# A change to a kernel

A Trainium2 kernel in Tile. Each change is traced through the code before it is run; then its result is given, and at the end why.

## The inputs

From the reference program:

~~~python
kernel_name = 'mk_gnn_resnorm_d1_gnn_r8_8e77fd'
~~~

The reference program's inputs, by name, type and shape:

~~~text
x: float32 [12500, 128]
src: int32 [412500]
dst: int32 [412500]
edge_attr_64: float32 [412500, 64]
L0_gnn_Wn: float32 [128, 128]
L0_gnn_bn: float32 [128]
L0_gnn_Wq: float32 [128, 128]
L0_gnn_bq: float32 [128]
L0_gnn_Wk: float32 [128, 128]
L0_gnn_bk: float32 [128]
L0_gnn_Wv: float32 [128, 128]
L0_gnn_bv: float32 [128]
L0_gnn_We: float32 [64, 128]
L0_gnn_be: float32 [128]
L0_gnn_A1: float32 [384, 128]
L0_gnn_b1: float32 [128]
L0_gnn_A2: float32 [128, 8]
L0_gnn_b2: float32 [8]
L0_gnn_gamma: float32 [128]
L0_gnn_beta: float32 [128]
~~~

## The kernel

This version passes the check below. Parts that the changes do not touch are left out, as marked.

~~~python
from contextlib import ExitStack
import numpy as np
import concourse.bass as bass
import concourse.tile as tile
from concourse import bass_isa, mybir
from concourse._compat import with_exitstack
from concourse.masks import make_identity
FP = mybir.dt.float32
BF = mybir.dt.bfloat16
I32 = mybir.dt.int32
U8 = mybir.dt.uint8
AF = mybir.ActivationFunctionType
ALU = mybir.AluOpType
AX = mybir.AxisListType
PSUM = bass.MemoryType.PSUM
DRAM = bass.MemoryType.DRAM
P = 128
D = 128
DE = 64
H = 8
EPS = 1e-5
SLOPE = 0.2
NB = 7
GT = 8
CG = 4
BLKS = 6
XA = 3
SPAN = 42
NP = 6
CUTS = 0, 0.1266, 0.2804, 0.4615, 0.6427, 0.8238, 1
TABS = 2
WIDTH = 14
HOLD = 7
LATE = 3
R = 4
WR = 260
CH = 52
FIRST = 39
# ... lines 39 to 43 left out
        def means(g0, g1):
            return [
                (min(e, g1 * GT * P) - g0 * GT * P) * max(0, -(-(n - b) // nb)) / n
                for b in range(nb)
            ]
        self.tiles = [
            max(-(-int(np.ceil(m + 4.4 * m**0.5)) // P) for m in means(*part))
            for part in self.parts
        ]
# ... lines 53 to 65 left out
    def bounds(self):
        out = []
        first = np.arange(self.nb + 1) * self.cap
        for p in range(NP):
            lo = first + np.array(self.lo[p] + [0]) if p < TABS else first
            end = first + np.array([self.tiles[p] * P] * self.nb + [self.trash])
            out.append(np.stack([first, lo, end]))
        return np.array(out, np.float32)
def general(
    ctx, tc, n_edges, x, xT, src, dst, ea, pack, rows_b, A2, b2, gamma, beta, out,
):
# ... lines 77 to 79 left out
    T = src.shape[1]
    G = T // GT
    HALF = GT * P // 2
    const = ctx.enter_context(tc.tile_pool(name="gconst", bufs=1))
    dram = ctx.enter_context(tc.tile_pool(name="gdram", bufs=1, space=DRAM))
    tq = dram.tile([rows, D], FP, name="tq")
    tk = dram.tile([rows, D], FP, name="tk")
    tv = dram.tile([rows, D], FP, name="tv")
    acc = [dram.tile([rows + P, D], FP, name=f"acc{r}") for r in range(R)]
    srcI = const.tile([P, T], I32)
    nc.sync.dma_start(out=srcI, in_=src)
    nc.vector.tensor_scalar(srcI, srcI, rows - 1, None, op0=ALU.min)
    dstI = const.tile([P, T], I32)
    nc.sync.dma_start(out=dstI, in_=dst)
    ident = const.tile([P, P], FP)
    make_identity(nc, ident)
    below = const.tile([P, P], FP)
# ... lines 97 to 101 left out
    spare = const.tile([P, 1], FP)
    nc.gpsimd.iota(spare, pattern=[[0, 1]], base=rows, channel_multiplier=1,
                   allow_small_or_imprecise_dtypes=True)
    eps = const.tile([P, 1], FP)
    nc.vector.memset(eps, EPS)
    def row_bcast(ap, n, name):
        t = const.tile([P, n], FP, name=name)
        nc.scalar.dma_start(out=t, in_=ap.to_broadcast([P, n]))
        return t
# ... lines 111 to 113 left out
    A2s = const.tile([D, H], FP)
    nc.scalar.dma_start(out=A2s, in_=A2)
    We2 = const.tile([P, 2, D], FP)
    with tc.tile_pool(name="gprep", bufs=1) as prep, tc.tile_pool(
        name="gnodes", bufs=3
    ) as nodes, tc.tile_pool(name="gpprep", bufs=1, space=PSUM) as pprep, tc.tile_pool(
        name="gpnode", bufs=4, space=PSUM
    ) as pnode:
        zero = prep.tile([P, (nb + 1) * D], FP)
# ... lines 123 to 130 left out
        banks = [pprep.tile([P, 2 * D], FP, name=name) for name in ("pw", "pe", "pb")]
# ... lines 132 to 136 left out
        for g in range(nb // NB):
            xt = nodes.tile([D, NB, P], FP)
            nc.sync.dma_start(out=xt, in_=xT[:, g * NB : (g + 1) * NB, :])
            ns = nodes.tile([P, 4, NB, D], FP)
            for j in range(NB):
                pn = pnode.tile([P, 4 * D], FP)
# ... lines 143 to 153 left out
    srcF = const.tile([P, T], FP)
    nc.vector.tensor_copy(srcF, srcI)
    toSpare = const.tile([P, T], FP)
    nc.vector.tensor_scalar(toSpare, srcF, -1.0, spare, op0=ALU.mult, op1=ALU.add)
    def gather(to, table, idx, t):
        nc.gpsimd.indirect_dma_start(
            out=to, out_offset=None, in_=table[:, :],
            in_offset=bass.IndirectOffsetOnAxis(ap=idx[:, t : t + 1], axis=0),
        )
    S = const.tile([P, T], FP)
    with tc.tile_pool(name="gea", bufs=3) as eap, tc.tile_pool(
        name="ggath", bufs=3
    ) as gp, tc.tile_pool(name="ghid", bufs=4) as hp, tc.tile_pool(
        name="gph", bufs=5, space=PSUM
    ) as php, tc.tile_pool(name="gpsc", bufs=2, space=PSUM) as pscp:
        for c0 in range(0, G, CG):
            ng = min(CG, G - c0)
            nt = ng * GT
            eat = eap.tile([P, CG, HALF], FP)
            nc.sync.dma_start(out=eat[:, :ng, :], in_=ea[:, c0 : c0 + ng, :])
            psc = pscp.tile([P, CG * GT, H], FP)
            for gi in range(ng):
                t0 = (c0 + gi) * GT
                qg = gp.tile([P, GT, D], FP)
                kg = gp.tile([P, GT, D], FP)
# ... lines 179 to 181 left out
                for h in range(2):
                    ph = php.tile([D, HALF], FP)
# ... lines 184 to 190 left out
                    low = hp.tile([D, HALF], FP)
                    nc.scalar.activation(low, ph, AF.Copy, scale=SLOPE)
                    hm = hp.tile([D, HALF], FP)
# ... lines 194 to 199 left out
            z = hp.tile([P, CG * GT, H], FP)
# ... lines 201 to 204 left out
            zl = hp.tile([P, CG * GT, H], FP)
# ... lines 206 to 217 left out
    mx = const.tile([P, 1], FP)
    nc.vector.tensor_reduce(mx, S, AX.X, ALU.max)
    mxa = const.tile([P, 1], FP)
    nc.gpsimd.partition_all_reduce(mxa, mx, P, bass_isa.ReduceOp.max)
    nmx = const.tile([P, 1], FP)
    nc.vector.tensor_scalar(nmx, mxa, -1.0 / H, None, op0=ALU.mult)
    sm = const.tile([P, 1], FP)
    nc.scalar.activation(S, S, AF.Exp, bias=nmx, scale=1.0 / H, accum_out=sm)
    sma = const.tile([P, 1], FP)
    nc.gpsimd.partition_all_reduce(sma, sm, P, bass_isa.ReduceOp.add)
    rs = const.tile([P, 1], FP)
    nc.vector.reciprocal(rs, sma)
    nc.vector.tensor_scalar(S, S, rs, None, op0=ALU.mult)
    with tc.tile_pool(name="gvg", bufs=3) as vp, tc.tile_pool(
        name="gsel", bufs=2 * GT + 2
    ) as sp, tc.tile_pool(name="gscr", bufs=2) as scrp, tc.tile_pool(
        name="gidx", bufs=3
    ) as ip, tc.tile_pool(name="gso", bufs=3) as op_, tc.tile_pool(
        name="gpT", bufs=4, space=PSUM
    ) as pTp, tc.tile_pool(name="gpo", bufs=4, space=PSUM) as pop:
        def front(g):
            vg = vp.tile([P, GT, D], FP)
            for i in range(GT):
                gather(vg[:, i, :], tv, dstI, g * GT + i)
            cnt = ip.tile([P, GT], FP)
            sels = []
            for q in range(GT // 4):
                pT = pTp.tile([P, 4, P], FP)
# ... lines 246 to 250 left out
                for i in range(4):
                    j = q * 4 + i
                    t = g * GT + j
                    sel = sp.tile([P, P], FP)
# ... lines 255 to 258 left out
                    scr = scrp.tile([P, P], FP)
# ... lines 260 to 265 left out
            mv = ip.tile([P, GT], FP)
            nc.vector.scalar_tensor_tensor(
                mv, cnt, 1.0, toSpare[:, cols], op0=ALU.min, op1=ALU.mult
            )
            idx = ip.tile([P, GT], I32)
            nc.vector.tensor_tensor(idx, mv, srcF[:, cols], op=ALU.add)
            return vg, sels, idx
        def back(g, vg, sels, idx):
            so = op_.tile([P, GT, D], FP)
            for q in range(GT // 4):
                po = pop.tile([P, 4, D], FP)
# ... lines 277 to 294 left out
    with tc.tile_pool(name="gfin", bufs=2) as fp, tc.tile_pool(name="gst", bufs=4) as stp:
        for g in range(nb // NB):
            bl = slice(g * NB, (g + 1) * NB)
            xs = fp.tile([P, NB, D], FP)
            nc.scalar.dma_start(out=xs, in_=x[:, bl, :])
            parts = fp.tile([P, R, NB, D], FP)
            for r in range(R):
                nc.sync.dma_start(
                    out=parts[:, r, :, :],
                    in_=acc[r][:rows, :].rearrange("(p b) d -> p b d", p=P)[:, bl, :],
                )
            y = fp.tile([P, NB, D], FP)
            nc.vector.tensor_add(y, parts[:, 0, :, :], parts[:, 1, :, :])
            y2 = fp.tile([P, NB, D], FP)
            nc.gpsimd.tensor_add(y2, parts[:, 2, :, :], parts[:, 3, :, :])
            nc.vector.tensor_add(y, y, y2)
            two_norms(nc, fp, stp, y, xs, gamma_b, beta_b, eps, out[:, bl, :])
def load_weights(nc, prep, pack, rows_b):
    pk = prep.tile([D, pack.shape[1] + 2 * D], FP, name="pk")
    bias = prep.tile([P, 5, D], FP, name="bias")
    cut = 7 * D
    nc.sync.dma_start(out=pk[:, 2 * D : 2 * D + cut], in_=pack[:, :cut])
    nc.scalar.dma_start(
        out=bias[:, 2:5, :].rearrange("p s d -> p (s d)"), in_=rows_b.to_broadcast([P, 3 * D])
    )
    nc.scalar.dma_start(out=pk[:, 2 * D + cut :], in_=pack[:, cut:])
    nc.vector.memset(bias[:, 1, :], 0.0)
    return pk, bias
def first_layer(nc, banks, pk, bias):
    W = pk[:, : 4 * D].rearrange("k (s d) -> k s d", s=4)
# ... lines 325 to 341 left out
def two_norms(nc, fp, stp, y, xs, gamma_b, beta_b, eps, out, norms=None):
    def stats(y):
        mv = stp.tile([P, NB, 2], FP)
        for j in range(NB):
            st = stp.tile([P, 6], FP)
            nc.vector.bn_stats(st, y[:, j, :])
            nc.vector.bn_aggr(mv[:, j, :], st)
        sd = stp.tile([P, NB], FP)
        nc.scalar.activation(sd, mv[:, :, 1], AF.Sqrt, bias=eps)
        rstd = stp.tile([P, NB], FP)
        nc.vector.reciprocal(rstd, sd)
        return mv, rstd
    def normed(to, y, mv, rstd):
        if norms is not None:
            off = stp.tile([P, NB], FP)
            nc.vector.scalar_tensor_tensor(
                off, mv[:, :, 0], -1.0, rstd, op0=ALU.mult, op1=ALU.mult
            )
            for j in range(NB):
# ... lines 361 to 365 left out
        for j in range(NB):
            nc.vector.tensor_scalar(
                to[:, j, :], y[:, j, :], mv[:, j, 0:1], rstd[:, j : j + 1],
                op0=ALU.subtract, op1=ALU.mult,
            )
    def wide(b):
        return b.rearrange("p (o d) -> p o d", o=1).to_broadcast([P, NB, D])
    n1 = fp.tile([P, NB, D], FP)
# ... lines 374 to 377 left out
    o = fp.tile([P, NB, D], FP)
# ... lines 379 to 383 left out
):
    nc = tc.nc
    nb = plan.nb
    T = src.shape[1]
    G = T // GT
    NBK = nb + 1
    EG = GT * P
    const = ctx.enter_context(tc.tile_pool(name="const", bufs=1))
    dram = ctx.enter_context(tc.tile_pool(name="dram", bufs=1, space=DRAM))
    qtab = dram.tile([P, nb, 3 * D], BF, name="qtab")
    kvtab = dram.tile([nb * P, 6 * D], BF, name="kvtab")
    htab = dram.tile([P, nb, D], FP, name="htab")
    xtab = dram.tile([P, nb, D], FP, name="xtab")
    atab = [dram.tile([P, nb, D], FP, name=f"atab{p}") for p in range(NP)]
    rtab = [dram.tile([plan.rows, WR], FP, name=f"rtab{k}") for k in range(TABS)]
    dtab = dram.tile([G, EG], U8, name="dtab")
    stab = dram.tile([G, 1], I32, name="stab")
    ident = const.tile([P, P], FP)
    make_identity(nc, ident)
    identB = const.tile([P, P], BF)
    nc.vector.tensor_copy(identB, ident)
    iotaE = const.tile([P, P, 4], BF)
    nc.gpsimd.iota(iotaE, pattern=[[1, P], [0, 4]], base=0, channel_multiplier=0,
                   allow_small_or_imprecise_dtypes=True)
    iotaP = const.tile([P, 1], FP)
    nc.gpsimd.iota(iotaP, pattern=[[0, 1]], base=0, channel_multiplier=1,
                   allow_small_or_imprecise_dtypes=True)
    eps = const.tile([P, 1], FP)
# ... lines 412 to 416 left out
    zeros = dram.tile([P, fmax, WR], FP, name="zeros")
    empty = None
    def empties(pool):
        nonlocal empty
        empty = pool.tile([P, fmax, WR], FP, name="empty")
        nc.gpsimd.memset(empty, 0.0)
        nc.sync.dma_start(out=zeros, in_=empty)
    def fill(k, n):
        b, top = 0, plan.tiles[k]
        while b < nb:
            m = 1
            while m < n and b + m < nb and plan.fill[k][b + m] == plan.fill[k][b]:
                m += 1
            a = plan.cap // P - plan.fill[k][b]
            if a < top:
                yield b, m, a, top - a
            b += m
    def fill_top(k, n):
        top, most = plan.tiles[k], plan.cap // P
        if top < most:
            for b in range(0, nb, n):
                yield b, min(n, nb - b), top, most - top
# ... lines 439 to 451 left out
    WeS = const.tile([P, D], FP)
    TM = max(min(2, WIDTH // t) * t for t in plan.tiles)
    work = ctx.enter_context(ExitStack())
    pool = lambda name, bufs, **k: work.enter_context(tc.tile_pool(name=name, bufs=bufs, **k))
    hp = pool("hid", 2)
    wts = hp.tile([D, TM * P], FP, name="hm")
# ... lines 458 to 461 left out
    def kv_rows(c):
        return kvtab[c * NB * P : (c + 1) * NB * P, :].rearrange("(p b) w -> p (b w)", p=P)
# ... lines 464 to 483 left out
    pscp = pool("psc", 1, space=PSUM)
    psmp = pool("psm", 2, space=PSUM)
    tab_pool = ctx.enter_context(ExitStack())
    xp, np_, tmp = (
        tab_pool.enter_context(tc.tile_pool(name=name, bufs=bufs))
        for name, bufs in (("xq", 2), ("nq", 1), ("eq", 1))
    )
    bad = const.tile([P, 4 + 2 * NP], FP)
    nc.vector.memset(bad, -1.0)
    blk = const.tile([P, T], BF)
    srcl = const.tile([P, T], U8)
    twin = const.tile([P, T], U8)
    start = const.tile([1, G], I32)
    chunks = [(0, min(FIRST, G))] + [(g, min(g + CH, G)) for g in range(FIRST, G, CH)]
    mm = const.tile([P, 2, len(chunks)], FP)
    nc.vector.memset(mm, 0.0)
    def edges(tmp, c, size):
# ... lines 501 to 503 left out
        if c:
            dI = tmp.tile([size, EG], I32, name="dI")
            nc.sync.dma_start(out=dI[:m, :], in_=dst_g[g0:g1, :])
            sI = tmp.tile([P, size * GT], I32, name="sI")
# ... lines 508 to 511 left out
        first = tmp.tile([size, 1], FP, name="first")
# ... lines 513 to 516 left out
        db = tmp.tile([size, EG], U8, name="db")
        nc.vector.tensor_scalar(db[:m, :], dI[:m, :], first[:m, :], None, op0=ALU.subtract)
        dl = tmp.tile([size, EG], BF, name="dl")
        nc.vector.tensor_scalar(dl[:m, :], dI[:m, :], first[:m, :], None, op0=ALU.subtract)
        row = tmp.tile([size, 1], I32, name="row")
# ... lines 522 to 530 left out
        q = tmp.tile([P, size * GT], FP, name="q")
        qm, sm = q[:, : m * GT], sI[:, : m * GT]
        nc.vector.tensor_scalar(
            qm, sm, 1.0 / nb, 0.5 / nb - 0.5, op0=ALU.mult, op1=ALU.add
        )
        nc.vector.tensor_scalar(qm, qm, 1.5 * 2.0**23, None, op0=ALU.add)
# ... lines 537 to 539 left out
        pad = tmp.tile([P, size * GT], FP, name="pad")
        nc.vector.tensor_scalar(
            pad[:, : m * GT], sm, nb * P - 0.5, float(nb), op0=ALU.is_gt, op1=ALU.mult
        )
        yield
        nc.vector.scalar_tensor_tensor(qm, qm, -float(nb), sm, op0=ALU.mult, op1=ALU.add)
        bf = blk[:, ts]
        nc.vector.tensor_add(bf, qm, pad[:, : m * GT])
        bg = bf.rearrange("p (g t) -> p g t", t=GT)
        tw = tmp.tile([P, size * GT], BF, name="tw")
        nc.vector.memset(tw, 0.0)
        tg = tw[:, : m * GT].rearrange("p (g t) -> p g t", t=GT)
        for d in range(1, GT):
            if d % 2:
                yield
            same = tmp.tile([P, size, GT], BF, name="same")
# ... lines 556 to 560 left out
    dI0 = tmp.tile([CH, EG], I32, name="dI")
    sI0 = tmp.tile([P, CH * GT], I32, name="sI")
    def load_first():
        m = chunks[0][1]
        nc.sync.dma_start(out=dI0[:m, :], in_=dst_g[:m, :])
        nc.sync.dma_start(out=xt0, in_=xN[:, 0, :, :])
        nc.sync.dma_start(out=sI0[:, : m * GT], in_=src[:, : m * GT])
    xt0 = xp.tile([D, NB, P], FP, name="xt")
    with tc.tile_pool(name="prep", bufs=1) as prep:
        bank = psmp.tile([P, 4 * P], FP, name="psm")
        banks = bank[:, : 2 * D], bank[:, 2 * D :], pscp.tile([P, 4 * P], FP, name="psc")
# ... lines 572 to 574 left out
        nodes = [
            php.tile([P, 4 * P], FP, name="ph"), php.tile([P, 4 * P], FP, name="ph"),
            psmp.tile([P, 4 * P], FP, name="psm"),
            pkvp.tile([P, 2, 2, 2 * D], FP, name="pkv").rearrange("p h i w -> p (h i w)"),
        ]
        sp = np_.tile([P, NB, 3, 2, D], BF, name="sp1")
# ... lines 581 to 601 left out
        for to, of in ((Wkv, W[:, 1:3, :]), (bias_kv, bias[:, 1:3, :]), (WeS, We_)):
            nc.vector.tensor_copy(to, of)
        for to, of in ((Wqh, W[:, 0:4:3, :]), (bias_qh, bias[:, 0:4:3, :])):
# ... lines 605 to 608 left out
    A2s = const.tile([D, 32], FP)
    b2_c = const.tile([P, 1], FP)
    headsum = const.tile([P, 4], FP)
    def heads_consts():
        nc.vector.memset(A2s, 0.0)
        nc.sync.dma_start(out=A2s[:, :H], in_=A2)
        nc.vector.memset(b2_c, 0.0)
        nc.vector.memset(headsum, 0.0)
        for j in range(4):
            nc.sync.dma_start(out=b2_c[32 * j : 32 * j + H, :], in_=b2)
            nc.vector.memset(headsum[32 * j : 32 * j + 32, j : j + 1], 1.0)
    def spans():
        lim = const.tile([P, 2], FP)
        for i, (op, most) in enumerate(((ALU.max, SPAN - 1.0), (ALU.min, 0.0))):
            nc.vector.tensor_reduce(lim[:, i : i + 1], mm[:, i, :], AX.X, op)
            sign = 1.0 if op == ALU.max else -1.0
            nc.vector.tensor_scalar(
                bad[:, i : i + 1], lim[:, i : i + 1], sign, -sign * most, op0=ALU.mult, op1=ALU.add
            )
    node = const.tile([P, 1], FP)
# ... lines 629 to 631 left out
    spare = const.tile([P, 1], FP)
# ... lines 633 to 636 left out
    above = const.tile([P, P], BF)
# ... lines 638 to 642 left out
    rest = const.tile([P, P], BF)
# ... lines 644 to 650 left out
    for t in sorted(set(plan.tiles)):
        placed[t] = const.tile([P, t], FP, name=f"placed{t}")
        nc.gpsimd.iota(placed[t], pattern=[[1, t]], base=-t * P, channel_multiplier=t,
                       allow_small_or_imprecise_dtypes=True)
    def begin(p):
        pcs[p] = pcp.tile([P, 4 * P], FP, name="pc")[:, :NBK]
        nc.tensor.matmul(
            pcs[p], ident[0:NP, p : p + 1].to_broadcast([NP, P]), firsts[0], start=True,
            stop=False, skip_group_check=True,
        )
    def make(p):
        g0, g1 = plan.parts[p]
        def load(g):
            if g >= G:
                return
            if g % 2 == 0:
                m = min(2, G - g)
                eat = eap.tile([P, 2, EG // 2], FP)
                nc.sync.dma_start(out=eat[:, :m, :], in_=ea[:, g : g + m, :])
                dstb = eap.tile([P, 2, EG], U8)
# ... lines 671 to 682 left out
            kvs = kvp.tile([P, 2 * D], BF)
# ... lines 684 to 691 left out
        def onehots(g):
            if g >= G:
                return
            oh = lp.tile([P, 2, NBK, 4], BF)
# ... lines 696 to 703 left out
            four = one.tile([P, NBK, 4], BF, name="four")
            nc.vector.tensor_add(four, oh[:, 0, :, :], oh[:, 1, :, :])
            few[g] = lp.tile([P, NBK, 2], BF, name="few")
            nc.vector.tensor_add(few[g], four[:, :, :2], four[:, :, 2:])
            ohd = wp.tile([P, EG], BF)
            nc.vector.tensor_scalar(ohd, data[g][1], node, None, op0=ALU.is_equal)
            ohds[g], ohs[g] = ohd, oh
        def count(g, m):
            for i in range(GT // 4):
                nc.tensor.matmul(
                    pcs[p + (g >= g1)], m, few[g][:, :, i], start=False, stop=False, skip_group_check=True
                )
        def before(g):
            if g >= G:
                return
            if g == g1:
                ended()
                begin(p + 1)
            elif p == 0 and g == plan.gate:
                gated()
            count(g, above)
        def masked(g):
            if g >= G:
                return
            ats[g] = one.tile([P, GT, NBK], FP, name="ats")
            nc.vector.tensor_tensor(
                ats[g].rearrange("p (h t) b -> p h t b", h=2),
                pcs[p + (g >= g1)].rearrange("p (o q b) -> p o q b", o=1, q=1)
                .to_broadcast([P, 2, 4, NBK]),
                ohs.pop(g).rearrange("p h b t -> p h t b"), op=ALU.mult,
            )
        def places(g):
            if g >= G:
                return
            pos = lp.tile([P, GT], FP)
            nc.vector.tensor_reduce(pos, ats.pop(g), AX.X, ALU.add)
            idx = ixp.tile([P, GT], I32)
            nc.vector.scalar_tensor_tensor(
                idx, pos, float(plan.rows - GT), twin[:, g * GT : (g + 1) * GT],
                op0=ALU.min, op1=ALU.add,
            )
            idxs[g] = idx
        def after(g):
            if g < G:
                count(g, rest)
                few.pop(g)
        def rows(g, j):
            (eat, _, kvs), ohd = data[g], ohds[g]
            pk = pkvp.tile([P, 2, 2, 2 * D], FP, name="pkv")
# ... lines 753 to 767 left out
        def evacuate(g, j, pk):
            rec = rp.tile([P, 2, 2, WR], FP)
# ... lines 770 to 790 left out
        def limits():
            lims[p] = [one.tile([P, NBK], FP, name=name) for name in ("low", "high")]
            for i, lim in enumerate(lims[p]):
                nc.sync.dma_start(
                    out=lim, in_=bounds[p, i + 1 : i + 2, :].to_broadcast([P, NBK])
                )
        def worst(a, b, to, c):
            nc.vector.tensor_tensor(to, a, b, op=ALU.subtract)
            nc.vector.tensor_reduce(bad[:, c : c + 1], to, AX.X, ALU.max)
        def gated():
            runf = one.tile([P, NBK], FP, name="run")
            nc.vector.tensor_copy(runf, pcs[p])
            worst(runf, lims[p][0], runf, 3 + 2 * NP)
        def ended():
            runf = one.tile([P, NBK], FP, name="run")
# ... lines 806 to 810 left out
            masks[p] = maskp.tile([P, nb * max(plan.tiles)], BF, name="mask")
# ... lines 812 to 817 left out
        if p == 0:
            firsts.append(const.tile([NP, NBK], FP, name="firsts"))
# ... lines 820 to 857 left out
    NU = len(units)
    ref = const.tile([P, NU + 1], FP)
    nc.gpsimd.memset(ref, 3e38)
    sums = const.tile([P, NU], FP)
    nc.gpsimd.memset(sums, 0.0)
    refs = const.tile([P, nb], FP)
    last = [NU]
    state = {}
    def sums_of(bp):
# ... lines 867 to 890 left out
        def do(step, fn, *args, late=0):
            steps.setdefault(max(step, 0), []).append((late, fn, args))
        def load(i):
            p, bs, t = units[i]
            cap, n, m = plan.cap, plans[i][0], len(bs)
            rt = bp.tile([P, TM, WR], FP, name="rt")
            nc.sync.dma_start(
                out=rt[:, :n, :].rearrange("p (u t) w -> p u (t w)", u=m),
                in_=rtab[p % TABS][bs[0] * cap : (bs[0] + m) * cap, :]
                .rearrange("(u c) w -> u c w", u=m)[:, : t * P, :]
                .rearrange("u (p t) w -> p u (t w)", p=P),
            )
            state[i] = dict(rt=rt, hm={}, oh={}, sel={})
        def load_q(i):
            bs = units[i][1]
            qs = qp.tile([P, 2, 3, D], BF, name="qs")
            nc.sync.dma_start(
                out=qs[:, : len(bs), :, :].rearrange("p b s d -> p b (s d)"),
                in_=qtab[:, bs[0] : bs[-1] + 1, :],
            )
            state[i]["qs"] = qs
        def sources(i):
            st, nt = state[i], plans[i][0]
            st["sl"] = slp.tile([P, TM], BF, name="sl")
            p, bs, t = units[i]
            nc.vector.scalar_tensor_tensor(
                st["sl"][:, :nt], masks[p][:, bs[0] * t : (bs[-1] + 1) * t], -1e30,
                st["rt"][:, :nt, 2 * D], op0=ALU.mult, op1=ALU.add,
            )
        def turn(i):
            st, nt = state[i], plans[i][0]
            st["pT"] = pscp.tile([P, 4 * P], FP, name="psc")
            nc.tensor.matmul(
                st["pT"][:nt, :P], st["sl"][:, :nt], identB, start=True, stop=True
            )
        def turned(i):
            st, nt = state[i], plans[i][0]
            st["slT"] = scp.tile([TM, P], U8, name="slT")
            nc.vector.tensor_scalar(
                st["slT"][:nt, :], st.pop("pT")[:nt, :P], 0.0, None, op0=ALU.max
            )
        def put(i):
            st, nt = state[i], plans[i][0]
            st["row"] = srow.tile([TM, P], U8, name="row")
            nc.sync.dma_start(out=st["row"][:nt, :], in_=st.pop("slT")[:nt, :])
        def spread(i):
            st, nt = state[i], plans[i][0]
            st["rowB"] = rowp.tile([P, TM * P], U8, name="rowB")
            nc.sync.dma_start(
                out=st["rowB"][:, : nt * P],
                in_=st.pop("row")[:nt, :].rearrange("t e -> (t e)")[None, :]
                .to_broadcast([P, nt * P]),
            )
        def onehot(i, t0, n, k):
            st = state[i]
            st["oh"][k] = op_.tile([P, 4 * P], BF, name="ohT")
            nc.vector.tensor_scalar(
                st["oh"][k][:, : n * P], st["rowB"][:, t0 * P : (t0 + n) * P], iotaP, None,
                op0=ALU.is_equal,
            )
        def hidden(i, t0, c, n, k):
            st = state[i]
            oh = st["oh"].pop(k)
            ph = php.tile([D, 4 * P], FP, name="ph")
# ... lines 955 to 969 left out
            if c == 0:
                st["hm"][t0 - c] = hp.tile([D, TM * P], FP, name="hm")
            st["ph", k] = ph
        def sloped(i, t0, c, n, k):
            hm = state[i]["hm"][t0 - c][:, c * P : (c + n) * P]
            nc.scalar.activation(hm, state[i]["ph", k][:, : n * P], AF.Copy, scale=SLOPE)
        def leaky(i, t0, c, n, k):
            hm, ph = state[i]["hm"][t0 - c][:, c * P : (c + n) * P], state[i].pop(("ph", k))
            nc.vector.tensor_tensor(hm, ph[:, : n * P], hm, op=ALU.max)
        def slices(m):
            sw = -(-m // 4)
            return sw, [(j, min(sw, m - j)) for j in range(0, m, sw)]
        def scores(i, t0, m):
# ... lines 983 to 985 left out
            psc = pscp.tile([P, 4 * P], FP, name="psc")
# ... lines 987 to 993 left out
                (32 * q, 32 * q + 32, n) for q, (_, n) in enumerate(sl) if q >= full
            ]
        def biased(i):
            st = state[i]
            psc, pieces = st["z"]
            z = zp_.tile([P, 4 * P], FP, name="z")
            st["z"] = z, pieces
            for p0, p1, n in pieces:
                nc.scalar.activation(
                    z[p0:p1, : n * P], psc[p0:p1, : n * P], AF.Identity, bias=b2_c[p0:p1, :]
                )
        def leaky_scores(i):
            z, pieces = state[i]["z"]
            for p0, p1, n in pieces:
                zs = z[p0:p1, : n * P]
                nc.vector.scalar_tensor_tensor(zs, zs, SLOPE, zs, op0=ALU.mult, op1=ALU.max)
        def heads(i, t0, m):
            st = state[i]
            sw, sl = slices(m)
            if t0 == 0:
                st["psS"] = psmp.tile([P, 4 * P], FP, name="psm")
            z = st.pop("z")[0]
            for j in range(sw):
                nv = sum(n > j for _, n in sl)
                nc.tensor.matmul(
                    st["psS"][:, t0 + j : t0 + j + (nv - 1) * sw + 1 : sw],
                    z[: 32 * nv, j * P : (j + 1) * P], headsum[: 32 * nv, :nv],
                    start=True, stop=True,
                )
        def maxima(i):
            st, nt = state[i], plans[i][0]
            st["S"] = scp.tile([P, TM], FP, name="S")
            nc.vector.scalar_tensor_tensor(
                st["S"][:, :nt], st["sl"][:, :nt], 0.0, st["psS"][:, :nt],
                op0=ALU.min, op1=ALU.add,
            )
            st["mx"] = scp.tile([P, 1], FP, name="mx")
            nc.vector.tensor_reduce(st["mx"], st["S"][:, :nt], AX.X, ALU.max)
        def maximum(i):
            st = state[i]
            psS = st["psS"]
            nc.tensor.matmul(
                psS[:, :P], st.pop("mx").to_broadcast([P, P]), ident, start=True, stop=True
            )
        def reference(i):
            st, u = state[i], i
            psS = st["psS"]
            m1 = scp.tile([P, 1], FP, name="m1")
            nc.vector.tensor_reduce(m1, psS[:, :P], AX.X, ALU.max)
            nc.vector.scalar_tensor_tensor(
                ref[:, u : u + 1], m1, -1.0 / H, ref[:, last[0] : last[0] + 1],
                op0=ALU.mult, op1=ALU.min,
            )
            last[0] = u
        def weights(i):
            st, nt, u = state[i], plans[i][0], i
            st["w"] = scp.tile([P, TM], FP, name="w")
            nc.scalar.activation(
                st["w"][:, :nt], st.pop("S")[:, :nt], AF.Exp, bias=ref[:, u : u + 1],
                scale=1.0 / H, accum_out=sums[:, u : u + 1],
            )
        def select(i, t0, n):
            st = state[i]
            ohs = selp.tile([P, P, 4], BF, name="ohs")
            nc.vector.tensor_tensor(
                ohs[:, :, :n], iotaE[:, :, :n],
                st["sl"][:, t0 : t0 + n].rearrange("p (o t) -> p o t", o=1)
                .to_broadcast([P, P, n]),
                op=ALU.is_equal,
            )
            st["sel"][t0] = ohs
        def weigh(i, t0, n):
            st = state[i]
            ohs = st["sel"].pop(t0)
            ohw = selp.tile([P, 4, P], FP, name="ohw")
            for j in range(n):
                nc.scalar.activation(
                    ohw[:, j, :], ohs[:, :, j], AF.Copy, scale=st["w"][:, t0 + j : t0 + j + 1]
                )
            st["sel"][t0] = ohw
        def before_it(i):
            p, bs, _ = units[i]
            if p:
                old = oldp.tile([P, 2, D], FP, name="old")
                nc.sync.dma_start(out=old[:, : len(bs), :], in_=atab[p - 1][:, bs[0] : bs[-1] + 1, :])
                state[i]["old"] = old
        def lowered(i):
            p, bs, _ = units[i]
            here, m = refs[:, bs[0] : bs[-1] + 1], len(bs)
            if p:
                state[i]["by"] = scp.tile([P, 2], FP, name="by")
                nc.scalar.activation(
                    state[i]["by"][:, :m], here, AF.Exp, bias=ref[:, i : i + 1], scale=-1.0
                )
            nc.scalar.activation(here, ref[:, i : i + 1].to_broadcast([P, m]), AF.Copy)
        def add(i, t0, n):
            st, t = state[i], units[i][2]
            ohw = st["sel"].pop(t0)
            for j in range(n):
                u, k = divmod(t0 + j, t)
                nc.tensor.matmul(
                    st["psS"][:, (1 + u) * P : (2 + u) * P], ohw[:, j, :],
                    st["rt"][:, t0 + j, D : 2 * D], start=(k == 0), stop=(k == t - 1),
                )
        def total(i):
            st, (p, bs, _) = state[i], units[i]
            m, psS = len(bs), st.pop("psS")
            st["part"] = scp.tile([P, 2, D], FP, name="part")
            if p == 0:
                nc.vector.tensor_copy(
                    st["part"][:, :m, :].rearrange("p u d -> p (u d)"), psS[:, P : (1 + m) * P]
                )
                return
            old, by = st.pop("old"), st.pop("by")
            for u in range(m):
                nc.vector.scalar_tensor_tensor(
                    st["part"][:, u, :], old[:, u, :], by[:, u : u + 1],
                    psS[:, (1 + u) * P : (2 + u) * P], op0=ALU.mult, op1=ALU.add,
                )
        def store(i):
            p, bs, _ = units[i]
            nc.sync.dma_start(
                out=atab[p][:, bs[0] : bs[-1] + 1, :], in_=state.pop(i)["part"][:, : len(bs), :]
            )
        for i, (nt, nk, s0, load_at, f, e, turn_at) in enumerate(plans):
            do(load_at, load, i)
            do(s0 - turn_at - 2 - e, sources, i)
            do(s0 - turn_at, turn, i)
            do(s0 - turn_at + 1 + e, turned, i)
            do(s0 - turn_at + 1 + e, put, i)
            do(s0 - turn_at + 3 + 2 * e, spread, i)
            do(s0 - 9, load_q, i)
            for k in range(nk):
                c = 4 * k
                n, s = min(4, nt - c), s0 + 2 * k
                do(s - 1 - e, onehot, i, c, n, k)
                do(s, hidden, i, c, c, n, k)
                do(s + 1, sloped, i, c, c, n, k, late=1)
                do(s + 2, leaky, i, c, c, n, k, late=1)
            z = s0 + 2 * nk + 1
            do(z, scores, i, 0, nt)
            do(z + 1 + e, biased, i)
            do(z + 2 + e, leaky_scores, i)
            do(z + 3 + 2 * e, heads, i, 0, nt)
            do(f, maxima, i)
            do(f + 1, maximum, i, late=1)
            do(f + 2 + e, reference, i)
            do(f + 3 + e, weights, i)
            do(f - 1, before_it, i)
            do(f + 6 + e, lowered, i)
            for j, t0 in enumerate(range(0, nt, 4)):
                n = min(4, nt - t0)
                do(f + 1 + e + 2 * j, select, i, t0, n)
                do(f + 3 + e + 2 * j, weigh, i, t0, n)
                do(f + 5 + e + 2 * j, add, i, t0, n)
            do(f + 5 + e + 2 * j + 1, total, i)
            do(f + 5 + e + 2 * j + 4, store, i)
        tail = plans[NU - sum(p == NP - 1 for p, _, _ in units)][3]
        closing(bp, do, tail, f + 3 + e, f + 5 + e + 2 * j + 4)
        order = lambda at: [(fn, args) for _, fn, args in sorted(at, key=lambda x: x[0])]
        return [order(steps.get(s, [])) for s in range(max(steps) + 1)], [
            max(starts[p] - HOLD, ends[p - 1] + 1) if p else 0 for p in range(NP)
        ]
    def closing(bp, do, s0, s1, s2):
        gb = {}
        def wide(b):
            return b.rearrange("p (o d) -> p o d", o=1).to_broadcast([P, NB, D])
        def three(b, k):
            return b[:, k * NB * D : (k + 1) * NB * D].rearrange("p (b d) -> p b d", d=D)
        def rows_x(g):
            gb["x", g] = t = rp.tile([P, 2, 2, WR], FP, name="rec")
            t = t.rearrange("p a b w -> p (a b w)")
            nc.sync.dma_start(out=three(t, 0), in_=x[:, g * NB : (g + 1) * NB, :])
            nc.sync.dma_start(out=t[:, NB * D : NB * D + D], in_=beta.to_broadcast([P, D]))
        def moved(g):
            t = gb["x", g].rearrange("p a b w -> p (a b w)")
            nc.gpsimd.tensor_add(three(t, 0), three(t, 0), wide(t[:, NB * D : NB * D + D]))
        def put_x(g):
            t = gb.pop(("x", g)).rearrange("p a b w -> p (a b w)")
            nc.sync.dma_start(out=xtab[:, g * NB : (g + 1) * NB, :], in_=three(t, 0))
        def load_gamma():
            gb["gamma"] = eap.tile([P, 2, EG // 2], FP, name="eat")[:, 0, :D]
            nc.sync.dma_start(out=gb["gamma"], in_=gamma.to_broadcast([P, D]))
        for g in range(ng):
            do(s0 + 24 + 12 * g, rows_x, g)
            do(s0 + 30 + 12 * g, moved, g)
            do(s0 + 34 + 12 * g, put_x, g)
        do(s0 + 30, load_gamma)
        def factors():
            fac, zz = (hp.tile([P, TM * P], FP, name="hm") for i in range(2))
            gb["ones"] = zz[:, NU : NU + P]
            nc.vector.memset(gb["ones"], 1.0)
            gb["nm"] = ref[:, last[0] : last[0] + 1]
            gb["facs"] = fac[:, NU : NU + nb]
            gb["fac"], gb["zz"] = fac[:, :NU], zz[:, :NU]
            nc.scalar.activation(gb["fac"], ref[:, :NU], AF.Exp, bias=gb["nm"], scale=-1.0)
        def whole():
            gb["zp"] = scp.tile([P, 1], FP, name="zp")
            nc.vector.tensor_mul(gb["zz"], sums, gb["fac"])
            nc.vector.tensor_reduce(gb["zp"], gb["zz"], AX.X, ALU.add)
        def spread_z():
            gb["pm"] = psmp.tile([P, 4 * P], FP, name="psm")
            nc.tensor.matmul(gb["pm"][:, 1:2], gb["ones"], gb["zp"], start=True, stop=True)
        def over_z():
            gb["rs"] = scp.tile([P, 1], FP, name="rs")
            nc.vector.reciprocal(gb["rs"], gb["pm"][:, 1:2])
        def lowered_all():
            nc.scalar.activation(gb["facs"], refs, AF.Exp, bias=gb["nm"], scale=-1.0)
        def scaled_all():
            nc.vector.tensor_scalar(gb["facs"], gb["facs"], gb["rs"], None, op0=ALU.mult)
        def checked(k):
            if k == 0:
                gb["bd"] = scp.tile([P, 1], FP, name="bd")
                nc.vector.tensor_reduce(gb["bd"], bad, AX.X, ALU.max)
            elif k == 1:
                nc.tensor.matmul(
                    gb["pm"][0:1, P : 2 * P], gb["bd"], ident, start=True, stop=True
                )
            else:
                b1x = scp.tile([1, 1], FP, name="b1x")
                nc.vector.tensor_reduce(b1x, gb["pm"][0:1, P : 2 * P], AX.X, ALU.max)
                nc.vector.tensor_scalar(flag, b1x, 0.0, None, op0=ALU.is_gt)
        do(s1, factors)
        do(s1 + 1, whole)
        do(s1 + 2, spread_z)
        do(s1 + 3, over_z)
        do(s1 + 3, lowered_all)
        do(s1 + 4, scaled_all)
        do(s1 + 1, checked, 0)
        do(s1 + 5, checked, 1)
        do(s1 + 7, checked, 2)
        def fetch(st):
            bl = st["bl"]
            rt = bp.tile([P, TM, WR], FP, name="rt").rearrange("p t w -> p (t w)")
            for k, (name, of) in enumerate((("hs", htab), ("part", atab[NP - 1]), ("xs", xtab))):
                st[name] = three(rt, k)
                nc.sync.dma_start(out=st[name], in_=of[:, bl, :])
        pairs = max(1, min(2, WIDTH // plan.tiles[NP - 1]))
        def diagonals(st):
            b0, b1 = st["bl"].start // pairs * pairs, st["bl"].stop
            n = -(-(b1 - b0) // pairs)
            rec = rp.tile([P, 2, 2, WR], FP, name="rec").rearrange("p a b w -> p (a b w)")
            dg = rec[:, : n * P].rearrange("p (n d) -> p n d", n=n)
            nc.gpsimd.tensor_tensor(
                dg, ident.rearrange("p (o d) -> p o d", o=1).to_broadcast([P, n, P]),
                gb["facs"][:, b0:b1:pairs].rearrange("p (n o) -> p n o", o=1)
                .to_broadcast([P, n, P]),
                op=ALU.mult,
            )
            st["dg"] = lambda b: dg[:, (b - b0) // pairs, :]
        def joined(st):
            g = st["bl"].start // NB
            if g % 3 == 0:
                pk = pkvp.tile([P, 2, 2, 2 * D], FP, name="pkv").rearrange("p h i w -> p h (i w)")
                st["y"] = pk[:, 0, :], pk[:, 1, :]
            elif g % 3 == 1:
                st["y"] = [php.tile([P, 4 * P], FP, name="ph") for _ in range(2)]
            else:
                st["y"] = (
                    pscp.tile([P, 4 * P], FP, name="psc"), pcp.tile([P, 4 * P], FP, name="pc")
                )
            for k, to in enumerate(st["y"]):
                m = min(4, NB - 4 * k)
                nc.tensor.matmul(
                    to[:, : m * P], ident,
                    st["hs"][:, 4 * k : 4 * k + m, :].rearrange("p b d -> p (b d)"),
                    start=True, stop=False,
                )
                for j in range(m):
                    nc.tensor.matmul(
                        to[:, j * P : (j + 1) * P], st["dg"](st["bl"].start + 4 * k + j),
                        st["part"][:, 4 * k + j, :], start=False, stop=(j == m - 1),
                    )
        def of(st, k, j):
            if k == 1:
                return st["y"][j // 4][:, j % 4 * P : (j % 4 + 1) * P]
            return st["n1"][:, j, :]
        def spread(st, k, j0, j1):
            if k == 1 and j0 == 0:
                own = (oldp, "old") if st["bl"].start // NB % 2 else (scp, "part")
                st["sm"] = own[0].tile([P, 2, D], FP, name=own[1])
            sm = st["sm"][:, k - 1, :]
            st["mv", k] = mv = sm[:, : 2 * NB].rearrange("p (b s) -> p b s", s=2)
            st["rstd", k], st["off", k] = sm[:, 2 * NB : 3 * NB], sm[:, 3 * NB : 4 * NB]
            for j in range(j0, j1):
                s6 = sm[:, 4 * NB + 6 * j : 4 * NB + 6 * j + 6]
                nc.vector.bn_stats(s6, of(st, k, j))
                nc.vector.bn_aggr(mv[:, j, :], s6)
        def root(st, k):
            nc.scalar.activation(st["rstd", k], st["mv", k][:, :, 1], AF.Sqrt, bias=eps)
        def scales(st, k):
            nc.vector.reciprocal(st["rstd", k], st["rstd", k])
            nc.vector.scalar_tensor_tensor(
                st["off", k], st["mv", k][:, :, 0], -1.0, st["rstd", k],
                op0=ALU.mult, op1=ALU.mult,
            )
        def normed(st, k):
            if k == 1:
                rec = rp.tile([P, 2, 2, WR], FP, name="rec").rearrange("p a b w -> p (a b w)")
                st["n1"] = three(rec, 0)
            for j in range(NB):
                nc.scalar.activation(
                    st["n1"][:, j, :], of(st, k, j), AF.Identity,
                    bias=st["off", k][:, j : j + 1], scale=st["rstd", k][:, j : j + 1],
                )
        def gained(st):
            nc.gpsimd.tensor_mul(st["n1"], st["n1"], wide(gb["gamma"]))
            nc.gpsimd.tensor_add(st["n1"], st["n1"], st["xs"])
        def leave(st):
            nc.sync.dma_start(out=out[:, st["bl"], :], in_=st["n1"])
        groups = [dict(bl=slice(g * NB, (g + 1) * NB)) for g in range(ng)]
        def at(s, t, fn, *args):
            if 0 <= t < ng:
                do(s, fn, groups[t], *args)
        first = s1 + 6
        for t in range(-4, ng + 3):
            s = first + t
            at(s, t + 4, fetch)
            at(s, t + 2, diagonals)
            at(s, t + 1, joined)
            at(s, t - 1, normed, 1)
            at(s, t, spread, 1, 0, 3)
            at(s, t - 3, scales, 2)
            at(s, t, spread, 1, 3, NB)
            at(s, t, root, 1)
            at(s, t - 3, normed, 2)
            at(s, t - 3, leave)
            at(s, t - 2, spread, 2, 0, 4)
            at(s, t, scales, 1)
            at(s, t - 2, spread, 2, 4, NB)
            at(s, t - 2, root, 2)
            at(s, t - 1, gained)
    def tables():
        jobs = [(True, c) for c in range(1, ng)] + [(False, g) for g in range(ng)]
        slots = {}
        def do(at, fn, *args):
            slots.setdefault(at, []).append((fn, args))
        def load_x(job):
            kv, g = job["of"]
            job["xt"] = xp.tile([D, NB, P], FP, name="xt")
            nc.sync.dma_start(
                out=job["xt"], in_=xN[:, g, :, :] if kv else xT[:, g * NB : (g + 1) * NB, :]
            )
        def product(job, n, b, m):
            kv, _ = job["of"]
            if b == 0:
                job["sp"] = np_.tile([P, NB, 3, 2, D], BF, name=f"sp{job['i'] % 2}")
                if not kv:
                    job["h"] = np_.tile([P, NB, D], FP, name=f"h{job['i'] % 2}")
            from_pool, name = ((php, "ph"), (php, "ph"), (pscp, "psc"), (psmp, "psm"))[n % 4]
            ph = from_pool.tile([P, 4 * P], FP, name=name)
            w = Wkv if kv else Wqh
            for k in range(m):
                to = ph[:, 2 * D * k : 2 * D * (k + 1)]
                nc.tensor.matmul(
                    to, job["xt"][:, b + k, :], w.rearrange("k s d -> k (s d)"),
                    start=(k == 0), stop=(k == m - 1),
                )
            job["ph", b] = ph[:, : 2 * D * m].rearrange("p (b t d) -> p b t d", b=m, t=2)
        def biased(job, b, m):
            kv, _ = job["of"]
            at, bias = (
                (job["ph", b][:, :, 1, :], bias_kv[:, 1:2, :].to_broadcast([P, m, D])) if kv
                else (
                    job["ph", b],
                    bias_qh.rearrange("p (o s) d -> p o s d", o=1).to_broadcast([P, m, 2, D]),
                )
            )
            nc.vector.tensor_tensor(at, at, bias, op=ALU.add)
        def piece(job, b, m, s):
            kv, _ = job["of"]
            sp = job["sp"]
            if kv:
                return job["ph", b], sp[:, b : b + m, s, :, :]
            sq = sp.rearrange("p b s t d -> p (b s t d)")[:, : NB * 3 * D].rearrange(
                "p (b s o d) -> p b s o d", b=NB, s=3, o=1
            )
            return job["ph", b][:, :, 0:1, :], sq[:, b : b + m, s, :, :]
        def rounded(job, b, m, s):
            of, to = piece(job, b, m, s)
            nc.scalar.activation(to, of, AF.Copy)
        def own(job, b, m):
            nc.scalar.activation(job["h"][:, b : b + m, :], job["ph", b][:, :, 1, :], AF.Copy)
        def left(job, b, m, s):
            of, less = piece(job, b, m, s)
            to = of if s == 0 else piece(job, b, m, s + 1)[1]
            nc.vector.tensor_tensor(to, of, less, op=ALU.subtract)
        def put(job):
            kv, g = job["of"]
            sp = job["sp"].rearrange("p b s t d -> p (b s t d)")
            if kv:
                nc.sync.nop()
                write = nc.sync.dma_start(out=kv_rows(g), in_=sp).ins
                tc.declare_no_dep(write, group="kvs", reason="rows that no window has reached")
                tc.add_to_no_dep_group(f"kv{g}", write)
                made_rows[0] = g
            else:
                made_rows[0] = ng
                bl = slice(g * NB, (g + 1) * NB)
                nc.sync.dma_start(out=htab[:, bl, :], in_=job["h"])
                nc.sync.dma_start(
                    out=qtab[:, bl, :],
                    in_=sp[:, : NB * 3 * D].rearrange("p (b w) -> p b w", b=NB),
                )
        n = 0
        for i, of in enumerate(jobs):
            job = dict(of=of, i=i)
            do(max(2 * n - 8, 0), load_x, job)
            for b in range(0, NB, 2):
                m, t = min(2, NB - b), 2 * n
                do(t, product, job, n, b, m)
                do(t + 1, biased, job, b, m)
                do(t + 2, rounded, job, b, m, 0)
                if not of[0]:
                    do(t + 2, own, job, b, m)
                do(t + 4, left, job, b, m, 0)
                do(t + 5, rounded, job, b, m, 1)
                do(t + 6, left, job, b, m, 1)
                n += 1
            do(t + 8, put, job)
        for t in range(max(slots) + 1):
            for fn, args in slots.get(t, []):
                fn(*args)
            yield
    def later():
        for c in range(1, len(chunks)):
            yield from edges(tmp, c, CH)
            yield
    def covered():
        most = np_.tile([1, G], FP, name="most")
        g = 0
        while g < G:
            h = g
            while h < G and ready.get(h, ng) == ready.get(g, ng):
                h += 1
            nc.vector.memset(most[:, g:h], float(3 * NB * P * ready.get(g, ng) - P))
            g = h
        nc.vector.tensor_tensor(most, start, most, op=ALU.subtract)
        nc.vector.tensor_reduce(bad[0:1, 2 + 2 * NP : 3 + 2 * NP], most, AX.X, ALU.max)
    with tc.manual_schedule():
        done = 0
        for p in range(NP + 1):
            a = make(p) if p < NP else iter(())
            na = 6 * (plan.parts[p][1] - plan.parts[p][0]) if p < NP else 0
            if p == 1:
                steps, starts = sums_of(pool("blk", BLKS))
            here = done
            until = 0 if p == 0 else starts[p] if p < NP else len(steps)
            n0 = na * 9 // 10
            fills = []
            if p == 0:
                i0 = 0
                for k, i1 in enumerate((6 * plan.gate - 12, n0)):
                    pieces = list(fill(k, 2))
                    fills += [
                        (i0 + (i1 - i0) * j // len(pieces), (k, *piece))
                        for j, piece in enumerate(pieces)
                    ]
                    i0 = i1
            if 0 < p <= TABS:
                pieces = list(fill_top(p - 1, 2))
                fills = [
                    (na // 8 + na * j // (2 * len(pieces)), (p - 1, *piece, zeros))
                    for j, piece in enumerate(pieces)
                ]
            fills = fills[::-1]
            tabs, made, nt = tables() if p == 0 else iter(()), 0, 2 * (2 * ng - 1) * -(-NB // 2) + 9
            more, sent, ne = later() if p == 0 else iter(()), 0, 11 * (len(chunks) - 1)
            for i, _ in enumerate(a):
                if p == 0 and i == 60:
                    heads_consts()
                while fills and fills[-1][0] <= i:
                    fill_piece(*fills.pop()[1])
                while made < nt and made * n0 < i * nt:
                    next(tabs, None)
                    made += 1
                while sent < ne and sent * n0 < i * ne:
                    next(more, None)
                    sent += 1
                while done < until and (done - here) * na < i * (until - here):
                    for fn, args in steps[done]:
                        fn(*args)
                    done += 1
            while done < until:
                for fn, args in steps[done]:
# ... lines 1479 to 1488 left out
def kernel_body(tc, n, n_edges, x, xT, src, dst, dst_g, bounds, xN, *rest):
    nc = tc.nc
    plan = Plan(n, n_edges, x.shape[1], src.shape[1] // GT)
    with tc.tile_pool(name="flag", bufs=1) as fpool:
        flag = fpool.tile([1, 1], I32)
        with ExitStack() as ctx:
            sorted_path(ctx, tc, plan, flag, x, xT, src, dst, dst_g, bounds, xN, *rest)
        other = nc.values_load(flag[0:1, 0:1], min_val=0, max_val=1)
        with tc.If(other > 0):
            with ExitStack() as ctx:
                general(ctx, tc, n_edges, x, xT, src, dst, *rest)
def kernel(**inputs):
# ... lines 1501 to 1509 left out
    def padded(v, rows, fill=0):
        o = np.full((rows, *v.shape[1:]), fill, v.dtype)
        o[: v.shape[0]] = v
        return o
# ... lines 1514 to 1539 left out
    for name, v in ins.items():
        v = np.ascontiguousarray(v)
        arrays[f"in_{name}"] = v
        args.append(
            nc.dram_tensor(
# ... lines 1545 to 1547 left out
    out = nc.dram_tensor("out_0", (P, nb, d), FP, kind="ExternalOutput").ap()
# ... lines 1549 to 1553 left out
~~~

## The check

Each version is built for the chip and then run in the instruction-level simulator with its race detector on. The run must end, and the outputs must be finite and agree with the reference within bounds. A version can fail by a data race, a semaphore race, a deadlock, NaN or inf, wrong values, a read of memory that it has not written, or a refusal by the build. The simulator fills memory that was never written with NaN and refuses most reads of bytes that still belong to an earlier tile. Tile gives a tile its slot at its first write; tiles of one tag take their slots in the order in which the code first writes them, while other ready work may be reordered; a deadlock over slots is found when the kernel is built. The race detector takes semaphore waits and drains, with what follows from them, as order. Queue order serves between TensorE's matmuls and transposes, except in the row-tile case below; on another engine it does not order a compute instruction's write after an earlier compute instruction's read, whatever the distance. It also counts as data races, when nothing orders them, two engines on one PSUM bank and 32-partition quadrant, reads included; two matmuls from different row tiles of one tiling mode into one bank and quadrant; and two Pool instructions in which different Q7 cores both read or both write the same 16 partitions, the cores being counted from each operand's start partition. A wait on an engine's compute instruction covers its earlier compute instructions. Most reads of SBUF or PSUM bytes last written under another tensor's name are refused, padding included.

## Change 1, to the kernel above

~~~diff
--- before.py
+++ after.py
@@ -1273,7 +1273,8 @@
                 own = (oldp, "old") if st["bl"].start // NB % 2 else (scp, "part")
                 st["sm"] = own[0].tile([P, 2, D], FP, name=own[1])
             sm = st["sm"][:, k - 1, :]
-            st["mv", k] = mv = sm[:, : 2 * NB].rearrange("p (b s) -> p b s", s=2)
+            c = 2 * P + 2 * NB * (2 * (st["bl"].start // NB % 8) + k - 1)
+            st["mv", k] = mv = gb["pm"][:, c : c + 2 * NB].rearrange("p (b s) -> p b s", s=2)
             st["rstd", k], st["off", k] = sm[:, 2 * NB : 3 * NB], sm[:, 3 * NB : 4 * NB]
             for j in range(j0, j1):
                 s6 = sm[:, 4 * NB + 6 * j : 4 * NB + 6 * j + 6]
~~~

### Trace

1. The diff has one hunk, in `spread` inside `closing`. It adds `c = 2 * P + 2 * NB * (2 * (g % 8) + k - 1)`, with g the node group. It moves `st["mv", k]` from the first 14 columns of `sm` (SBUF, tag old or part) into `gb["pm"]` (PSUM, tag psm). The `rstd`, `off` and `s6` columns of `sm` stay. Readers of the moved bytes are `root` (ScalarE) and `scales` (VectorE); the writer is `bn_aggr` (VectorE).

2. Do the columns fit? With P=128 and NB=7, g=0,k=1 gives c=256, columns 256..269. g=0,k=2 gives 270..283. g=3,k=2 gives 256+14·7=354, ending at 367. g=7,k=2 gives 256+14·15=466, ending at 479. The tile is `[P, 4 * P]` fp32, 512 columns, exactly one 2 KiB bank. All fit. The view of 14 columns splits into 7 pairs.

3. Is `gb["pm"]` defined in time? `do(s1 + 2, spread_z)` creates and writes it. `first = s1 + 6`, and group 0 reaches `spread, 1` at t=0, step s1+6. No line pops "pm". The local name `c` in `spread` shadows nothing used there.

4. Do other contents of pm collide? `spread_z` writes column 1 and `over_z` reads it at s1+3. `checked(1)` at s1+5 writes row 0, columns 128..255; `checked(2)` reads them at s1+7, after group 0's first `bn_aggr` at s1+6. The new columns begin at 256, so the flag row survives. The `start=True` of `checked(1)` clears written-bits over the bank, not data, and no matmul targets pm later. VectorE writes do not use those bits.

5. Is the slot held? pm now lives to the last `scales(…, 2)`. psmp has 2 slots, so would a later psm tile wait for it? Printed psm takers are the prologue, `tables` (p==0), `heads` at t0=0, and `spread_z`. The last unit's `heads` runs before its f, hence before s1+2. `joined` takes pkv, ph, psc and pc only. No later psm request exists in this path, so the longer lifetime blocks no slot. The `general` pools open after this context closes.

6. Are the operands legal? `bn_aggr` reads `s6` in SBUF and writes two fp32 values to PSUM; the Trainium skill's PSUM page permits 4-byte VectorE writes. `root` reads `mv[:, :, 1]`, a stride of 2 in fp32 from PSUM, and writes `rstd` in SBUF; slow at most. In `scales`, the `scalar_tensor_tensor` takes `mv[:, :, 0]` from PSUM and `rstd` from SBUF, so only one tensor input is in PSUM. No GpSimd or DMA touches mv: `gained` uses n1, gamma and xs.

7. Is everything written before it is read? `spread` for j 0..2 and then 3..6 fills all 14 columns before `root(1)` in the same step; k=2 uses 0..3 then 4..6 before `root(2)`. `scales(2)` comes one step later. The order holds for the first, middle and last groups. `sm` is still first written by `bn_stats` into `s6`, so its slot order is unchanged.

8. Does column reuse lose data? Group 8, if it exists, reuses group 0's columns eight steps later. Group 0's `scales(2)` runs at step first+3, its last mv read, well before first+8 in program order. Same-tile overlap is tracked by Tile, which supplies the wait.

9. Can ScalarE and VectorE meet on pm's bank? Middle trip t=4: `root(4,1)` reads pm, then `spread(2,2,0,4)` issues `bn_aggr` into other columns of the same bank with no data dependence. Columns being disjoint does not help, as collisions go by bank and quadrant. Both accesses are to the one tile, and Tile serialises any same-bank pair of two engines within a tensor, so `bn_aggr` waits for `root`. `manual_schedule` fixes order; the tile accesses are still ordinary traced ones, with no no-dep group on pm.

10. Read against read: `scales(t,1)` starts with `reciprocal` on `rstd`, which waits for `root(t,1)`. `root(t-2,2)` waits for `bn_aggr` issued after that `scales`, and the next step's `scales(…,2)` again waits through `rstd`. At t=0 and 1 no k=2 spread intervenes, so the chain is simpler. These pairs are ordered by data alone.

11. TensorE against VectorE: the `checked(1)` matmul, then `bn_aggr` at s1+6, is again one tile and one bank, hence a tracked wait. All edges run forward in program order, so no cycle forms.

12. Values are the same fp32 mean and variance. Of the statistics, `normed` reads only off and rstd, both still in `sm`; its partly omitted namesake in `two_norms` is unaffected. The riskiest new access is `bn_aggr` into pm's bank beside `root`'s read, closed by same-bank serialisation within one tile. The forecast is a pass.

Verdict before the run: it passes the check (chance of passing: 88 in 100).

### Result

The version passed the check.

## Why change 1 passed

A near version deadlocked:

~~~text
DeadlockException: Deadlock detected!
Tile psm_72908 (needed by I-72986, InstBNStatsAggregate from kernel.py::1283) is waiting for a slot of tag 'psm' (without tag= or offset=, a tile's tag is its name) of pool 'psm' (bufs=2); all of that tag's slots are held by psm_72834, psm_72907.
Tile pkv_73058 (needed by I-73059, InstMatmult from kernel.py::1258) is waiting for a slot of tag 'pkv' (without tag= or offset=, a tile's tag is its name) of pool 'pkv' (bufs=1); all of that tag's slots are held by pkv_72950.
[cut]
~~~

From that version to this one:

~~~diff
--- before.py
+++ after.py
@@ -1194,5 +1194,4 @@
         def spread_z():
             gb["pm"] = psmp.tile([P, 4 * P], FP, name="psm")
-            gb["mv"] = psmp.tile([P, 4 * P], FP, name="psm")
             nc.tensor.matmul(gb["pm"][:, 1:2], gb["ones"], gb["zp"], start=True, stop=True)
         def over_z():
@@ -1275,6 +1274,6 @@
                 st["sm"] = own[0].tile([P, 2, D], FP, name=own[1])
             sm = st["sm"][:, k - 1, :]
-            c = 2 * NB * (2 * (st["bl"].start // NB) + k - 1)
-            st["mv", k] = mv = gb["mv"][:, c : c + 2 * NB].rearrange("p (b s) -> p b s", s=2)
+            c = 2 * P + 2 * NB * (2 * (st["bl"].start // NB % 8) + k - 1)
+            st["mv", k] = mv = gb["pm"][:, c : c + 2 * NB].rearrange("p (b s) -> p b s", s=2)
             st["rstd", k], st["off", k] = sm[:, 2 * NB : 3 * NB], sm[:, 3 * NB : 4 * NB]
             for j in range(j0, j1):
~~~

The weak place is psm slot supply (`bufs=2`). When `closing` starts, the last unit's `psS` is likely still live. `total` pops it at `f + 6 + e + 2j`, while `s1 = f + 3 + e`, so with j of 2 or 3 it comes at s1+7 or s1+9. Group 0's first `bn_aggr` is at s1+6.

The near version made a second tile, `gb["mv"]`, whose first write is that `bn_aggr`. The message says psm_72908, needed by InstBNStatsAggregate, finds both slots held by psm_72834 and psm_72907. These are likely `psS` and `gb["pm"]`. Under `manual_schedule` the releasing `total` stands behind the blocked VectorE instruction, so the wait closes on itself. The pkv wait is likely downstream, as the stuck statistics keep an earlier group's `joined` output live.

This version asks for no slot. The tile `gb["mv"]` is replaced by columns from `2 * P` of `gb["pm"]`, whose slot `spread_z` takes at s1+2. Columns 256 to 479 miss column 1 and 128..255. Tile orders ScalarE and VectorE on one tile's bank. The deciding slot rule comes from the message.

The trace in hindsight. Step 5 decided it: "No later psm request exists in this path". It did not note that the last unit's `psS` can still hold the other slot at s1+6, which is what made a new tile fatal. It used f, whose value is not printed, but only through the printed order of `heads`, `maxima` and s1.

Step 4 has one loose phrase: the `start=True` of `checked(1)` "clears written-bits over the bank". Its output is row 0 only, so by the Trainium skill's PSUM page the bits of quadrant 0 alone are cleared; nothing depends on it. Columns, steps and trips otherwise recount correctly. Step 10's read pairs omit `checked(2)` at s1+7, which `scales(0,1)` already orders behind `root(0,1)`. The pass settles the shared-bank doubt of step 9 for the checker; on the chip it is not run.

To carry over. When a result moves into PSUM under a manual schedule, count which tiles of the tag are live at the new tile's first write and whether their last reader stands later in the order. Reusing free columns of a live tile needs no slot, but needs disjoint columns and ordered engines on that bank.
